# A change to a kernel

A Trainium2 kernel in raw Bass. Each change is traced through the code before it is run; then its result is given, and at the end why.

## The inputs

The reference program's inputs, by name, type and shape:

~~~text
x: float32 [16, 64, 128]
ctx_1024: float32 [16, 1601, 128]
mask_BxS2_bk0: bool [16, 1601]
L0_xattn_Wq: float32 [128, 1024]
L0_xattn_Wkv: float32 [128, 2048]
L0_xattn_Wo: float32 [1024, 128]
L0_xattn_ln1_w: float32 [128]
L0_xattn_ln1_b: float32 [128]
L0_xattn_ln2_w: float32 [128]
L0_xattn_ln2_b: float32 [128]
L0_attn_norm_w: float32 [128]
L0_attn_norm_b: float32 [128]
L0_attn_W_in: float32 [128, 256]
L0_attn_W_gate: float32 [128, 256]
L0_attn_W_dt: float32 [256, 256]
L0_attn_b_dt: float32 [256]
L0_attn_W_B: float32 [256, 16]
L0_attn_W_C: float32 [256, 16]
L0_attn_A_log: float32 [256, 16]
L0_attn_W_out: float32 [256, 128]
L0_ffn_g1: float32 [128]
L0_ffn_g2: float32 [128]
L0_ffn_Wq: float32 [128, 128]
L0_ffn_Wkc: float32 [32, 128]
L0_ffn_Wvc: float32 [32, 128]
L0_ffn_Wo: float32 [128, 128]
L0_ffn_Wr: float32 [8, 128]
L0_ffn_expert_bias: float32 [8]
L0_ffn_sW1: float32 [128, 128]
L0_ffn_sW2: float32 [128, 128]
L0_ffn_sW3: float32 [128, 128]
L0_ffn_eW1: float32 [8, 128, 128]
L0_ffn_eW2: float32 [8, 128, 128]
L0_ffn_eW3: float32 [8, 128, 128]
L1_xattn_g1: float32 [128]
L1_xattn_b1: float32 [128]
L1_xattn_g2: float32 [128]
L1_xattn_b2: float32 [128]
L1_xattn_Wq: float32 [128, 1024]
L1_xattn_Wkv: float32 [128, 2048]
L1_xattn_Wout: float32 [1024, 128]
L1_attn_in_proj_w: float32 [512, 128]
L1_attn_conv_w: float32 [256, 1, 4]
L1_attn_conv_b: float32 [256]
L1_attn_A_log: float32 [4]
L1_attn_dt_w: float32 [4, 256]
L1_attn_dt_b: float32 [4]
L1_attn_B_w: float32 [256, 256]
L1_attn_C_w: float32 [256, 256]
L1_attn_D: float32 [4]
L1_attn_ln_w: float32 [256]
L1_attn_ln_b: float32 [256]
L1_attn_out_proj_w: float32 [128, 256]
L1_ffn_w_gate: float32 [352, 128]
L1_ffn_w_up: float32 [352, 128]
L1_ffn_w_down: float32 [128, 352]
~~~

## The kernel

This version passes the check below. Parts that the changes do not touch are left out, as marked.

~~~python
from contextlib import ExitStack
import numpy as np
import concourse.bass as bass
from concourse import mybir
F32 = mybir.dt.float32
F16 = mybir.dt.float16
BF16 = mybir.dt.bfloat16
U8 = mybir.dt.uint8
U32 = mybir.dt.uint32
I32 = mybir.dt.int32
ALU = mybir.AluOpType
ACT = mybir.ActivationFunctionType
AX = mybir.AxisListType
P = 128
B, L, D = 16, 64, 128
TOK = B * L
NT = TOK // P
PAIRS = B // 2
S = 1601
# ... lines 20 to 24 left out
HL = H * L
# ... lines 26 to 29 left out
FT = -(-FI // P)
# ... lines 31 to 38 left out
    def __init__(self, eng, sem, base=0):
        self.eng, self.sem, self.base, self.n = eng, sem, base, 0
# ... lines 41 to 79 left out
def constants(nc, glob, name):
    ident, fold = glob["ident"], glob["fold"]
    made = glob["sem"](f"{name}_made")
    with nc.Block() as block:
        @block.gpsimd
        def _(pool):
            pool.memset(ident[:, :], 0.0).then_inc(made, 1)
            pool.wait_ge(made, 1)
            pool.affine_select(out=ident[:, :], in_=ident[:, :], compare_op=ALU.not_equal, fill=1.0, base=0,
                               pattern=[[-1, P]], channel_multiplier=1).then_inc(made, 1)
            pool.wait_ge(made, 2)
            pool.affine_select(out=fold[:, :], in_=ident[:, :], compare_op=ALU.not_equal, fill=-1.0, base=-(P - 1),
                               pattern=[[0, P]], channel_multiplier=1).then_inc(made, 1)
            pool.wait_ge(made, 3)
def cross_attention(nc, glob, name, ctx_dram, mask_dram, w_dram):
    masked = mask_dram is not None
    ident, fold, xres = glob["ident"], glob["fold"], glob["xres"]
    with ExitStack() as st:
        def sb(n, shape, dt=F32):
            return st.enter_context(nc.sbuf_tensor(f"{name}_{n}", shape, dt))
        def sem(n):
            return glob["sem"](f"{name}_{n}")
        psum = st.enter_context(nc.psum_tensor(f"{name}_psum", [P, 8, 512], F32))
# ... lines 103 to 107 left out
        vec = sb("vec", [P, 4])
# ... lines 109 to 160 left out
        def halves(pool, n):
# ... lines 162 to 166 left out
            pool.tensor_tensor(x16[:, 1, :, :], xt[:, :, :], x16[:, 0, :, :], ALU.subtract).then_inc(x16_ready, 1)
# ... lines 168 to 229 left out
        with ExitStack() as pre:
            def tmp(n, shape, dt=F32):
                return pre.enter_context(nc.sbuf_tensor(f"{name}_{n}", shape, dt))
# ... lines 233 to 268 left out
            with nc.Block() as block:
                @block.sync
                def _(sp):
                    q, kv, o = w_dram["Wq"], w_dram["Wkv"], w_dram["Wo"]
                    for k, n in enumerate(("w1", "b1", "w2", "b2")):
                        sp.dma_start(vec[:, k:k + 1], w_dram[n].rearrange("(d o) -> d o", o=1)).then_inc(vec_in, 16)
# ... lines 275 to 332 left out
                def _(act):
                    for n in range(N_PREP):
                        if n in by_act:
                            act.wait_ge(prep_ready, n + 1)
                            out, src = copy_of(n, by_act[n])
                            act.activation(out, src, ACT.Copy).then_inc(prep_act, 1)
                        elif n == LATX:
                            act.wait_ge(prep_ready, n + 1)
                            act.activation(latT_hi[:, :], slot_of(n), ACT.Copy).then_inc(latT_hi_ready, 1)
                        elif n in halved:
                            act.wait_ge(prep_ready, n + 1)
                            k = halved[n] - 1
                            act.activation(heads_of(qk_hi[k // 2], 8 * (k % 2)), by_heads(n), ACT.Copy).then_inc(qk_hi_ready, 1)
                            if k == 1:
                                act.wait_ge(lnT_ready, 1)
                                act.activation(lnT_hi[:, :], lnT[:, :], ACT.Copy).then_inc(lnT_hi_ready, 1)
                @block.gpsimd
                def _(pool):
# ... lines 351 to 364 left out
                    pool.tensor_tensor(lat_lo[:, 0, :, :], latx[:, :, :], lat_hi[:, 0, :, :], ALU.subtract).then_inc(lat16_ready, 1)
                @block.vector
                def _(v):
# ... lines 368 to 400 left out
                    v.tensor_tensor(latT_lo[:, :], slot_of(LATX), latT_hi[:, :], ALU.subtract).then_inc(latT_lo_ready, 1)
                    for n in halved:
                        k = halved[n] - 1
                        v.wait_ge(qk_hi_ready, k + 1)
                        v.tensor_tensor(heads_of(qk_lo[k // 2], 8 * (k % 2)), by_heads(n), heads_of(qk_hi[k // 2], 8 * (k % 2)),
                                        ALU.subtract).then_inc(qk_lo_ready, 1)
                        if k == 1:
                            v.wait_ge(lnT_hi_ready, 1)
                            v.tensor_tensor(lnT_lo[:, :], lnT[:, :], lnT_hi[:, :], ALU.subtract).then_inc(prep_done, 1)
# ... lines 410 to 412 left out
        attention_loop(nc, glob, name, st, sb, sem, psum, locals(), mask_dram, context_stats, context_normal)
# ... lines 414 to 418 left out
def attention_loop(nc, glob, name, st, sb, sem, psum, held, mask_dram, context_stats, context_normal):
    ident, xres = glob["ident"], glob["xres"]
# ... lines 421 to 424 left out
    NC_ = HL // P
# ... lines 426 to 531 left out
        def ready(self, item, bank=1):
            return 2 * (base_items(self.i, self.par, self.first, 0) + self.index[item]) + 1 + bank
        def free(self, item, bank=1):
# ... lines 535 to 540 left out
        def ready(self, item, bank=1):
# ... lines 542 to 564 left out
    def queries_part(a, bank, aux, q, k):
        src = aux[:, 512 * bank:512 * bank + 512].rearrange("p (c h k l) -> p c h k l", h=2, k=2, l=L)[:, :, :, k, :]
        c = (a % 2) * (NC_ // 2) + bank * (NC_ // 4)
        if k == 0:
            dst = q[a // 2][0][:, c:c + NC_ // 4, :].rearrange("p c (h l) -> p c h l", l=L)
        else:
            dst = q[:, (a // 2) * HL + c * P:(a // 2) * HL + (c + NC_ // 4) * P].rearrange("p (c h l) -> p c h l", h=2, l=L)
# ... lines 572 to 586 left out
    with nc.Block() as block:
# ... lines 588 to 800 left out
        def _(act):
            def parts(at, item):
# ... lines 803 to 809 left out
                for bank in range(2):
# ... lines 811 to 813 left out
                    high, src = queries_part(a, bank, at.place(item), q_hi, 0)
                    act.activation(high, src, ACT.Copy, scale=Q_UNIT).then_inc(hi_ready, 1)
            def probabilities(u, at):
# ... lines 817 to 824 left out
                act.activation(p_hi[r][rows, :], score[r][rows, :], ACT.Exp, scale=SCORE_UNIT, **bias).then_inc(p_hi_ready, 1)
                act.activation(score[r][rows, :], score[r][rows, :], ACT.Exp, scale=SCORE_UNIT, **bias).then_inc(p32_ready, 1)
# ... lines 827 to 830 left out
            def body(at):
# ... lines 832 to 838 left out
                act.activation(sum_c[:, 0:8, at.par, :], acc[0].rearrange("p (h l) -> p h l", l=L), ACT.Copy).then_inc(sum_out, 1)
            every(act, before, body)
        @block.gpsimd
        def _(pool):
            def low(whole, lo, hi):
                return pool.tensor_tensor(lo, whole, hi, ALU.subtract)
            def later_high(at):
# ... lines 846 to 848 left out
                for half in range(2):
                    for s in range(2):
                        dst, src = later_part(s, q_hi, half)
                        pool.tensor_copy(dst, src).then_inc(hi_ready, 2)
# ... lines 853 to 939 left out
        def _(v):
# ... lines 941 to 949 left out
            def consume(at, item):
                kind, a = item
                aux = at.place(item)
                if kind == "q":
                    for bank in range(2):
                        v.wait_ge(hi_ready, at.n * HI_PARTS + 2 * a + bank + 1)
                        (hi, src), (lo, _) = (queries_part(a, bank, aux, q, 0) for q in (q_hi, q_lo))
                        v.scalar_tensor_tensor(lo, src, Q_UNIT, hi, ALU.mult, ALU.subtract).then_inc(aux_free, 1)
# ... lines 958 to 981 left out
                elif kind == "turn":
# ... lines 983 to 987 left out
                    v.tensor_tensor(shift_rows[:, :, 0, :], shift[:, :, :], turned, ALU.subtract)
                    v.tensor_tensor(shift[:, :, :], shift[:, :, :], turned, ALU.subtract).then_inc(aux_free, 2)
                    v.wait_ge(aux_free, at.free(item))
                    v.tensor_tensor(shift_rows[:, :, 1, :], shift[:, :, :], shift_rows[:, :, 0, :], ALU.subtract).then_inc(shift_ready, 1)
# ... lines 992 to 1019 left out
            def body(at):
                for u in range(STEPS):
                    j, r = u // 2, u % RING
                    rows = slice(0, TAIL if j == CT else P)
                    v.wait_ge(p32_ready, at.half + u + 1)
                    v.tensor_tensor(p_lo[r][rows, :], score[r][rows, :], p_hi[r][rows, :], ALU.subtract).then_inc(p_lo_ready, 1)
# ... lines 1026 to 1058 left out
def selective_scan(nc, glob, w):
    name, ident, xres = "ssm", glob["ident"], glob["xres"]
    DI, N = 256, 16
# ... lines 1062 to 1064 left out
    CW = TOK // HALVES
    with ExitStack() as st:
        def sb(n, shape, dt=F32):
            return st.enter_context(nc.sbuf_tensor(f"{name}_{n}", shape, dt))
        def sem(n):
            return glob["sem"](f"{name}_{n}")
        psum = st.enter_context(nc.psum_tensor(f"{name}_psum", [P, 8, 512], F32))
        slot = [psum[:, 2 * k:2 * k + 2, :].rearrange("p a b -> p (a b)") for k in range(4)]
        vec, b_dt = sb("vec", [P, 2]), sb("b_dt", [P, KH])
# ... lines 1074 to 1080 left out
        xnT = sb("xnT", [P, TOK])
        gate, dt, dtz = ([sb(f"{n}{k}", [P, TOK]) for k in range(KH)] for n in ("gate", "dt", "dtz"))
        pick, bc = sb("pick", [2 * N, N, P]), sb("bc", [2 * N, TOK])
        bc_dram = glob["bc_dram"]
        c_row = [sb(f"c_row{q}", [P, TOK]) for q in range(2)]
        state = [[sb(f"state{q}{k}", [P, TOK]) for k in range(KH)] for q in range(2)]
        read = [[sb(f"read{q}{k}", [P, TOK]) for k in range(KH)] for q in range(2)]
        drive = [sb(f"drive{k}", [P, TOK]) for k in range(KH)]
        b_wide, drive_p = sb("b_wide", [P, TOK]), sb("drive_p", [P, TOK])
# ... lines 1090 to 1102 left out
        decay = [psum[:, 6 + c, :] for c in range(HALVES)]
        def half(c):
            return slice(c * CW, (c + 1) * CW)
# ... lines 1106 to 1118 left out
        with nc.Block() as block:
            @block.sync
            def _(sp):
# ... lines 1122 to 1126 left out
                for k, n in enumerate(("norm_w", "norm_b")):
                    sp.dma_start(vec[:, k:k + 1], w[n].rearrange("(d o) -> d o", o=1)).then_inc(vec_in, 16)
# ... lines 1129 to 1134 left out
                for s in range(N):
                    if s > 1:
                        sp.wait_ge(read_ready, (s - 1) * KH)
                    if s % 2 == 0 and s + 2 < N:
                        if s:
                            sp.wait_ge(drive_p_ready, s // 2)
                        sp.dma_start(b_wide[:, :], bc_dram[s + 2:s + 3, :].to_broadcast([P, TOK])).then_inc(b_in, 16)
                    sp.dma_start(c_row[s % 2][:, :], bc_dram[N + s:N + s + 1, :].to_broadcast([P, TOK])).then_inc(c_in[s % 2], 16)
# ... lines 1143 to 1160 left out
            def _(pe):
                def product(dst, parts, made):
                    for c in range(HALVES):
                        for n, (a, b) in enumerate(parts):
                            ins = pe.matmul(dst[:, half(c)], a, b[:, half(c)], start=n == 0, stop=n == len(parts) - 1)
                    ins.then_inc(made, 1)
# ... lines 1167 to 1184 left out
                for k in range(KH):
                    product(slot[1 + k], [(W_fold[:, k * P:(k + 1) * P], xnT)], dt_made)
                product(slot[3][0:2 * N, :], [(W_fold[:, DI:WIDE], xnT)], bc_made)
                for k in range(KH):
                    if k == 1:
                        pe.wait_ge(dt_exp, 1)
                    product(slot[k], [(W_in[:, k * P:(k + 1) * P], xnT)], z_made)
                def rows(o):
# ... lines 1193 to 1198 left out
                    product(b_row, [(pick[:, o.s, :], bc)], b_ready)
# ... lines 1200 to 1207 left out
                for k in range(KH):
                    pe.wait_ge(dtz_ready, k + 1)
                    product(slot[k], [(W_gate[:, k * P:(k + 1) * P], xnT)], gate_made)
# ... lines 1211 to 1226 left out
            def _(act):
                act.activation(pick[:, :, :], ident[0:2 * N, 0:N].unsqueeze(2).to_broadcast([2 * N, N, P]), ACT.Copy).then_inc(pick_ready, 1)
                act.wait_ge(in_turned, 1)
                act.activation(W_inT[:, :], slot[2][:, 0:DI], ACT.Copy).then_inc(inT_ready, 1)
# ... lines 1231 to 1233 left out
                act.activation(W_fold[:, :], slot[3][:, 0:WIDE], ACT.Copy).then_inc(fold_ready, 1)
                act.wait_ge(vec_in, 48)
                act.wait_ge(turned, 1)
                act.activation(xnT[:, :], slot[0], ACT.Identity, scale=vec[:, 0:1], bias=vec[:, 1:2]).then_inc(xnT_ready, 1)
# ... lines 1238 to 1241 left out
                act.activation(bc[:, :], slot[3][0:2 * N, :], ACT.Copy).then_inc(bc_ready, 1)
# ... lines 1243 to 1247 left out
                def body(o):
                    for k in range(KH):
                        if o.first:
                            act.wait_ge(dt_ready, k + 1)
                        for c in range(HALVES):
                            if not (o.first and k == 0):
                                act.wait_ge(state_ready, o.states(k, c - 1))
                            act.activation(decay[c], dt[k][:, half(c)], ACT.Exp, scale=A[:, k, o.s:o.s + 1]).then_inc(decay_ready, 1)
                    if o.first:
                        for k in range(KH):
                            act.wait_ge(gate_made, k + 1)
                            act.activation(gate[k][:, :], slot[k], ACT.Copy).then_inc(gate_copied, 1)
# ... lines 1260 to 1264 left out
            def _(v):
# ... lines 1266 to 1268 left out
                for x, r in ((xn, r2), (u, r1)):
                    for t in range(NT):
                        ins = v.tensor_scalar(x[:, t, :], xres[:, t, :], mv[:, t, 0:1], r[:, t:t + 1], ALU.subtract, ALU.mult)
# ... lines 1272 to 1314 left out
def expert_block(nc, glob, w):
    name, ident, xres = "moe", glob["ident"], glob["xres"]
    NE, TOP, NH, DK = 8, 2, 4, 32
    Q, K4, VR, O, UP, GATED, DOWN = 0, 1, 2, 3, 4, 4 + 1 + NE, 4 + 2 * (1 + NE)
    NW = 4 + 3 * (1 + NE)
    GT = 4
    GROUPS = NT // GT
    WR = DK + NE
    WT_ITEMS = [range(0, UP)] + [range(k, min(k + 8, NW)) for k in range(UP, NW, 8)]
    with ExitStack() as st:
        def sb(n, shape, dt=F32):
            return st.enter_context(nc.sbuf_tensor(f"{name}_{n}", shape, dt))
        def sem(n):
            return glob["sem"](f"{name}_{n}")
# ... lines 1329 to 1334 stand in the diff
        r1, r2 = roots[:, 0, :], roots[:, 1, :]
        u, nx, xf = sb("u", [P, NT, D]), sb("nx", [P, NT, D]), sb("xf", [P, NT, D])
        nxT, qT, k4T, xfT = (sb(n, [P, TOK]) for n in ("nxT", "qT", "k4T", "xfT"))
        vals = sb("vals", [P, NT, 2, DK])
        mxs, sums = ([sb(f"{n}{g}", [P, GT, NH]) for g in range(GROUPS)] for n in ("mxs", "sums"))
        less, probs = ([sb(f"{n}{g}", [P, GT, NH, L]) for g in range(GROUPS)] for n in ("less", "probs"))
        probsT = [sb(f"probsT{g}", [P, GT, NH // 2, P]) for g in range(GROUPS)]
        heads_outT = [sb(f"heads_outT{g}", [P, GT * P]) for g in range(GROUPS)]
        lg, rw = sb("lg", [P, NT, NE]), sb("rw", [P, NT, NE])
        col = [sb(f"col{k}", [P, NT]) for k in range(4)]
        best, place = sb("best", [P, NT, 8]), sb("place", [P, NT, 8], U32)
        placef, eq = sb("placef", [P, NT, TOP]), [sb(f"eq{k}", [P, NT, NE]) for k in range(TOP)]
# ... lines 1347 to 1353 stand in the diff
            sem(n) for n in ("q_made", "k_made", "v_made", "q_ready", "k_ready", "v_ready", "s_made", "less_ready", "exp_ready", "probs_ready",
                             "pT_made", "pT_ready", "ho_made", "ho_ready", "o_made", "x1_ready"))
        pT_ready_v = sem("pT_ready_v")
        (xf_ready, xf_turned, xfT_ready, lg_made, lg_read, rw_less, rw_exp, top_less, top_exp, comb_ready) = (
# ... lines 1358 to 1363 stand in the diff
            @block.sync
            def _(sp):
                sp.dma_start(W[:, Q, :], w["Wq"]).then_inc(heads_in, 16)
                for h in range(NH):
                    sp.dma_start(W[DK * h:DK * h + DK, K4, :], w["Wkc"]).then_inc(heads_in, 16)
                sp.dma_start(W[0:DK, VR, :], w["Wvc"]).then_inc(heads_in, 16)
                sp.dma_start(W[DK:WR, VR, :], w["Wr"]).then_inc(heads_in, 16)
                sp.dma_start(W[:, O, :], w["Wo"]).then_inc(heads_in, 16)
                for k, n in enumerate(("g1", "g2")):
                    sp.dma_start(vec[:, k:k + 1], w[n].rearrange("(d o) -> d o", o=1)).then_inc(heads_in, 16)
                for at, s, e, loaded in ((UP, "sW1", "eW1", up_in), (GATED, "sW3", "eW3", gated_in), (DOWN, "sW2", "eW2", down_in)):
                    sp.dma_start(W[:, at, :], w[s]).then_inc(loaded, 16)
                    sp.dma_start(W[:, at + 1:at + 1 + NE, :], w[e].rearrange("e f d -> f e d")).then_inc(loaded, 16)
                sp.dma_start(bias_r[:, :], w["expert_bias"].rearrange("(o e) -> o e", o=1).to_broadcast([P, NE])).then_inc(bias_in, 16)
            HEADS_IN = 16 * (2 + 1 + NH + 3)
# ... lines 1379 to 1386 stand in the diff
                    for c in range(2):
                        cols = slice(c * 512, c * 512 + 512)
                        ins = pe.matmul(dst[:, cols], lhs, rhs[:, cols], start=True, stop=True)
                    ins.then_inc(made, 1)
                def weights(n, dst):
                    for k, j in enumerate(WT_ITEMS[n]):
                        rows = WR if j == VR else P
                        ins = pe.transpose(dst[:, k * P:k * P + rows], W[0:rows, j, :], ident[0:rows, 0:rows])
# ... lines 1395 to 1403 left out
                pe.wait_ge(wt_ready, 1)
                pe.wait_ge(nxT_ready, 1)
                product(slot[2], WT[:, Q, :], nxT, q_made)
                product(slot[3], WT[:, K4, :], nxT, k_made)
# ... lines 1408 to 1410 left out
                for t in range(NT):
                    for b in range(2):
                        own = slice(t * P + L * b, t * P + L * b + L)
                        for h in range(NH):
                            r = slice(DK * h, DK * h + DK)
                            ins = pe.matmul(psum[L * b:L * b + L, h, t * L:(t + 1) * L], qT[r, own], k4T[r, own], start=True, stop=True)
                ins.then_inc(s_made, 1)
                for t in range(NT):
                    for b in range(2):
                        for r in (slice(0, L), slice(L, P)):
                            ins = pe.matmul(slot[2][r, (2 * t + b) * DK:(2 * t + b + 1) * DK], nxT[:, t * P + L * b:t * P + L * b + L], WT[:, VR, 0:DK],
                                            start=True, stop=True)
                ins.then_inc(v_made, 1)
                for n in range(1, len(WT_ITEMS)):
# ... lines 1425 to 1427 left out
                    if n > 2:
                        pe.wait_ge(wt_ready, n - 1)
# ... lines 1430 to 1437 left out
                def values(g):
                    pe.wait_ge(wt_ready, len(WT_ITEMS))
                    pe.wait_ge((pT_ready, pT_ready_v)[g], 1)
                    for t in range(GT):
                        for b in range(2):
                            for h in range(NH):
                                r = slice(L * (h % 2), L * (h % 2) + L)
                                ins = pe.matmul(psum[DK * h:DK * h + DK, 4 + g, t * P + L * b:t * P + L * b + L], vals[r, g * GT + t, b, :],
                                                probsT[g][r, t, h // 2, L * b:L * b + L], start=True, stop=True)
                    ins.then_inc(ho_made, 1)
                def project(g):
                    pe.wait_ge(ho_ready, g + 1)
                    for t in range(GT):
                        ins = pe.matmul(psum[:, 6 + g, t * P:(t + 1) * P], heads_outT[g][:, t * P:(t + 1) * P], WT[:, O, :], start=True, stop=True)
                    ins.then_inc(o_made, 1)
                turn(0)
                values(0)
                turn(1)
                project(0)
                values(1)
                project(1)
# ... lines 1459 to 1491 stand in the diff
                    items = WT_ITEMS[n]
                    act.wait_ge(wt_made, n + 1)
                    if n == 0:
                        act.activation(WT[:, 0:VR, :].rearrange("p j d -> p (j d)"), src[:, 0:VR * P], ACT.Copy)
                        act.activation(WT[:, VR, 0:WR], src[:, VR * P:VR * P + WR], ACT.Copy)
                        act.activation(WT[:, O, :], src[:, O * P:(O + 1) * P], ACT.Copy).then_inc(wt_ready, 1)
                    else:
                        act.activation(WT[:, items[0]:items[-1] + 1, :].rearrange("p j d -> p (j d)"), src[:, 0:len(items) * P], ACT.Copy).then_inc(wt_ready, 1)
                def exps(g):
                    act.wait_ge(less_ready, g + 1)
                    act.activation(less[g][:, :, :, :], less[g][:, :, :, :], ACT.Exp, scale=float(1.0 / np.sqrt(np.float32(DK)))).then_inc(exp_ready, 1)
                weights(0, slot[0])
                act.wait_ge(turned, 1)
                act.activation(nxT[:, :], slot[1], ACT.Copy, scale=vec[:, 0:1]).then_inc(nxT_ready, 1)
                act.wait_ge(q_made, 1)
                act.activation(qT[:, :], slot[2], ACT.Copy).then_inc(q_ready, 1)
                act.wait_ge(v_made, 1)
                act.activation(vals[:, :, :, :].rearrange("p t b d -> p (t b d)"), slot[2][:, 0:2 * NT * DK], ACT.Copy).then_inc(v_ready, 1)
# ... lines 1510 to 1512 left out
                for n in range(2, len(WT_ITEMS)):
                    weights(n, slot[2 + n % 2])
                act.wait_ge(pT_made, 1)
                act.activation(probsT[0][:, :, :, :].rearrange("p t k c -> p (t k c)"), slot[0], ACT.Copy).then_inc(pT_ready, 1)
                for g in range(GROUPS):
# ... lines 1518 to 1524 stand in the diff
                        act.activation(rw[:, :, :], lg[:, :, :], ACT.Exp).then_inc(rw_exp, 1)
                        act.wait_ge(top_less, 1)
                        act.activation(col[1][:, :], col[0][:, :], ACT.Exp).then_inc(top_exp, 1)
                    act.wait_ge(up_made, e + 1)
# ... lines 1529 to 1534 stand in the diff
                normal_stats(v, steps, xres, stats, mv)
                twice_normal(v, steps, mv, roots, rt, rv, RMS_EPS)
                for t in range(NT):
                    ins = v.tensor_scalar(nx[:, t, :], xres[:, t, :], mv[:, t, 0:1], r2[:, t:t + 1], ALU.subtract, ALU.mult)
                ins.then_inc(norm_ready, 1)
                for t in range(NT):
                    steps.mark(v.tensor_scalar(u[:, t, :], xres[:, t, :], mv[:, t, 0:1], r1[:, t:t + 1], ALU.subtract, ALU.mult))
# ... lines 1542 to 1545 left out
                for g in range(GROUPS):
                    steps.link(v.tensor_reduce(mxs[g][:, :, :], scores(g), AX.X, ALU.max))
                    v.tensor_tensor(less[g][:, :, :, :], scores(g), mxs[g][:, :, :].unsqueeze(3).to_broadcast(blocks), ALU.subtract).then_inc(less_ready, 1)
# ... lines 1549 to 1555 left out
                for g in range(GROUPS):
                    v.wait_ge(o_made, g + 1)
                    part = u[:, g * GT:(g + 1) * GT, :].rearrange("p t d -> p (t d)")
                    v.tensor_tensor(part, part, psum[:, 6 + g, :], ALU.add).then_inc(x1_ready, 1)
# ... lines 1560 to 1563 left out
                steps.link(v.scalar_tensor_tensor(rv[:, 0, :], rv[:, 0, :], RMS_EPS, var, ALU.add, ALU.add))
                rsqrt(v, steps, r1, rv[:, 0, :], rt[:, 0, :])
                for t in range(NT):
                    ins = v.tensor_scalar(xf[:, t, :], u[:, t, :], r1[:, t:t + 1], None, ALU.mult)
                ins.then_inc(xf_ready, 1)
                wide = [P, NT, NE]
# ... lines 1570 to 1578 stand in the diff
                        v.wait_ge(res_ready, 1)
                        res = xres[:, :, :].rearrange("p t d -> p (t d)")
                        v.tensor_tensor(res, res, slot[2], ALU.add).then_inc(added, 1)
                        return
                    v.wait_ge(added, e)
                    for t in range(NT):
# ... lines 1585 to 1590 stand in the diff
                v.wait_ge(lg_made, 1)
                v.wait_ge(bias_in, 16)
                logits = slot[3][:, 0:NT * NE].rearrange("p (t e) -> p t e", e=NE)
                v.tensor_tensor(lg[:, :, :], logits, bias_r[:, :].unsqueeze(1).to_broadcast(wide), ALU.add).then_inc(lg_read, 1)
                v.wait_ge(lg_read, 1)
                steps.link(v.tensor_reduce(col[0][:, :], lg[:, :, :], AX.X, ALU.max))
                v.tensor_tensor(lg[:, :, :], lg[:, :, :], col[0][:, :].unsqueeze(2).to_broadcast(wide), ALU.subtract).then_inc(rw_less, 1)
# ... lines 1598 to 1606 left out
                v.tensor_tensor(col[0][:, :], best[:, :, 1], best[:, :, 0], ALU.subtract).then_inc(top_less, 1)
# ... lines 1608 to 1614 left out
                steps.link(v.reciprocal(col[2][:, :], col[2][:, :]))
                steps.link(v.tensor_tensor(col[3][:, :], col[1][:, :], col[2][:, :], ALU.mult))
                for k in range(TOP):
                    steps.mark(v.tensor_tensor(eq[k][:, :, :], eq[k][:, :, :], col[2 + k][:, :].unsqueeze(2).to_broadcast(wide), ALU.mult))
                steps.wait()
# ... lines 1620 to 1629 stand in the diff
    for g in (1, 2):
        r = slice(32 * g, 32 * g + 32)
        steps.mark(v.tensor_tensor(rest[r, :], src[r, :], parts[r, :], ALU.subtract))
    steps.wait()
    for g in (1, 2):
        r = slice(32 * g, 32 * g + 32)
        ins = steps.mark(v.tensor_copy(parts[r, :], rest[r, :]))
    steps.wait()
    r = slice(64, 96)
    steps.link(v.tensor_tensor(rest[r, :], rest[r, :], parts[r, :], ALU.subtract))
    v.tensor_copy(parts[r, :], rest[r, :]).then_inc(ready, 1)
def state_space_block(nc, glob, w, w_next):
    name, ident, xres = "ssd", glob["ident"], glob["xres"]
    DI, NH, DC = 256, 4, 4
    KH = DI // P
    IN, OUT, BW, CW = 0, 4, 6, 10
    NW = 14
    DW = NW * P
    PR = NT // 2
    with ExitStack() as st:
        def sb(n, shape, dt=F32):
            return st.enter_context(nc.sbuf_tensor(f"{name}_{n}", shape, dt))
        def sem(n):
            return glob["sem"](f"{name}_{n}")
        psum = st.enter_context(nc.psum_tensor(f"{name}_psum", [P, 8, 512], F32))
        slot = [psum[:, 2 * k:2 * k + 2, :].rearrange("p a b -> p (a b)") for k in range(4)]
        W, WT, dtw, dtwT = sb("W", [P, NW, P]), sb("WT", [P, NW, P]), sb("dtw", [NH, DI]), sb("dtwT", [P, KH, NH])
# ... lines 1657 to 1659 left out
        until, after, unseen = sb("until", [P, P]), sb("after", [P, P]), sb("unseen", [P, P])
        stats, mv = sb("stats", [P, NT, 6]), sb("mv", [P, NT, 2])
        r1, rt, rv = (sb(n, [P, NT]) for n in ("r1", "rt", "rv"))
        u, uT = sb("u", [P, NT, D]), sb("uT", [P, TOK])
        xc, xs, zs = ([sb(f"{n}{k}", [P, TOK]) for k in range(KH)] for n in ("xc", "xs", "zs"))
        bT, cT = ([sb(f"{n}{k}", [P, TOK]) for k in range(KH)] for n in ("bT", "cT"))
# ... lines 1666 to 1671 left out
        yl, yg = ([sb(f"{n}{k}", [P, TOK]) for k in range(KH)] for n in ("yl", "yg"))
        DOWN = 2 * FT * D
        WB = (DOWN + FI) // FBLOCK
        Wall = sb("Wall", [P, DOWN + FI])
# ... lines 1676 to 1680 left out
        turned_at = (psum[:, 1, :], psum[:, 3, :], psum[:, 5, :])
        (matrices_in, vectors_in, steps_v, steps_p, masks_ready, norm_ready, wt_made, wt_ready, turned, uT_ready, x_made, z_made, conv_steps,
         conv_ready, xs_ready, zs_ready, b_made, c_made, bc_ready_a, bc_ready_v, dt_made, dneg_ready, dt_exp, dt_ln, A_exp) = (
            sem(n) for n in ("matrices_in", "vectors_in", "steps_v", "steps_p", "masks_ready", "norm_ready", "wt_made", "wt_ready", "turned", "uT_ready", "x_made",
# ... lines 1685 to 1691 left out
        def place(t, h):
            k = ((h % 2) * 2 + t) * 2 + h // 2
            return slice(k * P, k * P + P)
        with nc.Block() as block:
            @block.sync
            def _(sp):
# ... lines 1698 to 1705 left out
                for dst, n in ((ln_w, "ln_w"), (ln_b, "ln_b")):
                    sp.dma_start(dst[:, :], w[n].rearrange("(k p) -> p k", p=P), allow_slow_non_contiguous=True).then_inc(vectors_in, 16)
                for dst, n in ((dt_b, "dt_b"), (A, "A_log"), (skip, "D")):
                    sp.dma_start(dst[:, :], w[n].rearrange("(o h) -> o h", o=1).to_broadcast([P, NH])).then_inc(vectors_in, 16)
# ... lines 1710 to 1714 left out
                sp.dma_start(Wall[:, DOWN:DOWN + FI], w_next["w_down"]).then_inc(next_in, 16)
# ... lines 1716 to 1735 left out
            def _(pe):
# ... lines 1737 to 1750 left out
                def product(dst, parts, made):
                    for c in range(2):
                        cols = slice(c * 512, c * 512 + 512)
                        for n, (a, b) in enumerate(parts):
                            ins = pe.matmul(dst[:, cols], a, b[:, cols], start=n == 0, stop=n == len(parts) - 1)
                    ins.then_inc(made, 1)
                keep_clock(pe, slot[3], ident, 5)
                pe.wait_ge(wt_ready, 3)
                pe.wait_ge(uT_ready, 1)
                product(slot[3], [(WT[:, IN, :], uT)], x_made)
                product(slot[0], [(WT[:, IN + 1, :], uT)], x_made)
                product(slot[1], [(WT[:, IN + 2, :], uT)], z_made)
                product(slot[2], [(WT[:, IN + 3, :], uT)], z_made)
                pe.wait_ge(xs_ready, 2)
                for m in range(KH):
                    product(slot[(3, 0)[m]], [(WT[:, BW + 2 * m + k, :], xs[k]) for k in range(KH)], b_made)
                pe.wait_ge(zs_ready, 2)
                for m in range(KH):
                    product(slot[(1, 2)[m]], [(WT[:, CW + 2 * m + k, :], xs[k]) for k in range(KH)], c_made)
# ... lines 1770 to 1794 left out
                def pairs(n):
# ... lines 1796 to 1799 left out
                    for t in range(2):
                        cols = slice((2 * n + t) * P, (2 * n + t + 1) * P)
                        for h in range(NH):
                            r = slice(L * (h % 2), L * (h % 2) + L)
                            ins = pe.matmul(slot[3][:, place(t, h)], bT[h // 2][r, cols], cT[h // 2][r, cols], start=True, stop=True)
                    ins.then_inc(g_made, 1)
                def outputs(n):
# ... lines 1807 to 1811 left out
                    for t in range(2):
                        for h in range(NH):
                            ins = pe.matmul(psum[:, 2 * (n % 2), t * DI + h * L:t * DI + (h + 1) * L], mix[n % 2][:, place(t, h)],
# ... lines 1815 to 1829 left out
                for t in range(FT):
                    ins = pe.transpose(turned_at[2][0:FWIDTH[t], t * P:(t + 1) * P], Wall[:, DOWN + t * P:DOWN + t * P + FWIDTH[t]], ident[:, :])
# ... lines 1832 to 1841 left out
                for t in range(NT):
                    for k in range(KH):
                        ins = pe.matmul(slot[0][:, t * P:(t + 1) * P], yg[k][:, t * P:(t + 1) * P], WT[:, OUT + k, :], start=k == 0, stop=k == KH - 1)
                ins.then_inc(out_made, 1)
            @block.scalar
            def _(act):
# ... lines 1848 to 1850 left out
                act.activation(WT[:, 0:6, :].rearrange("p j d -> p (j d)"), slot[0][:, 0:6 * P], ACT.Copy).then_inc(wt_ready, 1)
                act.activation(dtwT[:, :, :].rearrange("p k h -> p (k h)"), slot[0][:, 6 * P:6 * P + KH * NH], ACT.Copy).then_inc(wt_ready, 1)
                act.wait_ge(turned, 1)
                act.activation(uT[:, :], slot[2], ACT.Copy).then_inc(uT_ready, 1)
# ... lines 1855 to 1861 left out
                act.activation(bT[0][:, :], slot[3], ACT.Copy).then_inc(bc_ready_a, 1)
                act.wait_ge(c_made, 1)
                act.activation(cT[0][:, :], slot[1], ACT.Copy).then_inc(bc_ready_a, 1)
# ... lines 1865 to 1868 left out
                for g in range(2):
                    act.wait_ge(xtok_made, g + 1)
                    act.activation(xtok[:, 4 * g:4 * g + 4, :, :].rearrange("p t h c -> p (t h c)"), slot[g], ACT.Copy).then_inc(xtok_ready, 1)
# ... lines 1872 to 1877 left out
                act.activation(gateT[:, :], turned_at[0][:, 0:FI], ACT.Copy)
                act.activation(upT[:, :], turned_at[1][:, 0:FI], ACT.Copy)
                for t in range(FT):
                    ins = act.activation(downT[0:FWIDTH[t], t, :], turned_at[2][0:FWIDTH[t], t * P:(t + 1) * P], ACT.Copy)
                ins.then_inc(wq_out, 1)
                for k in range(KH):
                    act.wait_ge(y_turned, k + 1)
                    act.activation(yl[k][:, :], slot[2 + k], ACT.Identity, scale=ln_w[:, k:k + 1], bias=ln_b[:, k:k + 1]).then_inc(yl_ready, 1)
            @block.vector
            def _(v):
# ... lines 1888 to 1892 left out
                for t in range(NT):
                    ins = v.tensor_scalar(u[:, t, :], xres[:, t, :], mv[:, t, 0:1], r1[:, t:t + 1], ALU.subtract, ALU.mult)
                ins.then_inc(norm_ready, 1)
                v.wait_ge(wt_made, 2)
                v.tensor_copy(WT[:, BW:NW, :].rearrange("p j d -> p (j d)"), slot[1]).then_inc(wt_ready, 1)
                v.wait_ge(vectors_in, VECTORS_IN)
                for k in range(KH):
                    v.wait_ge(x_made, k + 1)
                    src = slot[(3, 0)[k]].rearrange("p (b l) -> p b l", l=L)
                    dst = xc[k][:, :].rearrange("p (b l) -> p b l", l=L)
                    steps.link(v.tensor_scalar(dst, src, conv_w[:, k, DC - 1:DC], None, ALU.mult))
                    for s in range(1, DC):
                        ins = v.scalar_tensor_tensor(dst[:, :, s:L], src[:, :, 0:L - s], conv_w[:, k, DC - 1 - s:DC - s], dst[:, :, s:L], ALU.mult, ALU.add)
# ... lines 1906 to 1934 left out
                for half in range(2):
                    ts = slice(4 * half, 4 * half + 4)
# ... lines 1937 to 1939 left out
                def sums(n):
# ... lines 1941 to 1943 left out
                    v.tensor_tensor(yt[:, 2 * n:2 * n + 2, :].rearrange("p t c -> p (t c)"), psum[:, 2 * (n % 2), :],
# ... lines 1945 to 1960 left out
                for t in range(NT):
                    ins = v.tensor_scalar(yn[:, t, :], yt[:, t, :], mv[:, t, 0:1], r1[:, t:t + 1], ALU.subtract, ALU.mult)
# ... lines 1963 to 1970 left out
def quantize(v, steps, x, big, xn, scale, rinv):
    shape = list(x.shape)
    steps.link(v.tensor_reduce(scale, x, AX.X, ALU.max, apply_absolute_value=True))
    steps.link(v.tensor_scalar(scale, scale, 1.0 / 6.0, 1e-12, ALU.mult, ALU.max))
    steps.link(v.reciprocal(rinv, scale))
# ... lines 1976 to 1980 left out
    steps.link(v.tensor_tensor(xn, xn, big, ALU.subtract))
    return v.tensor_tensor(x, xn, scale.unsqueeze(2).to_broadcast(shape), ALU.mult)
def fp4_block(nc, glob):
    name, ident, xres = "fp4", glob["ident"], glob["xres"]
# ... lines 1985 to 1989 left out
    HB = max(GT * FI, UT * D) // FBLOCK
    with ExitStack() as st:
        def sb(n, shape, dt=F32):
            return st.enter_context(nc.sbuf_tensor(f"{name}_{n}", shape, dt))
        def sem(n):
            return glob["sem"](f"{name}_{n}")
        psum = st.enter_context(nc.psum_tensor(f"{name}_psum", [P, 8, 512], F32))
        slot = [psum[:, 2 * k:2 * k + 2, :].rearrange("p a b -> p (a b)") for k in range(4)]
# ... lines 1998 to 2001 left out
        scale, rinv = sb("scale", [P, HB]), sb("rinv", [P, HB])
        act_gate = [sb(f"act_gate{k}", [P, FI]) for k in range(2)]
        h, hT = sb("h", [P, NT, FI]), [sb(f"hT{k}", [P, FT, P]) for k in range(2)]
        (steps_v, u_ready, u_turned, uT_ready, gate_made, up_made, gate_ready, h_ready, hq_ready, h_turned, hT_ready, out_made) = (
            sem(n) for n in ("steps_v", "u_ready", "u_turned", "uT_ready", "gate_made", "up_made", "gate_ready", "h_ready", "hq_ready",
                             "h_turned", "hT_ready", "out_made"))
        with nc.Block() as block:
            @block.tensor
            def _(pe):
                def turn(g):
                    pe.wait_ge(u_ready, g + 1)
                    for t in range(UT):
                        ins = pe.transpose(psum[:, 4 + g, t * P:(t + 1) * P], u[:, g * UT + t, :], ident[:, :])
                    ins.then_inc(u_turned, 1)
                def up(t):
# ... lines 2017 to 2021 left out
                    pe.matmul(psum[:, 2 * (t % 2), 0:FI], left, gateT[:, :], start=True, stop=True).then_inc(gate_made, 1)
                    pe.matmul(psum[:, 2 * (t % 2) + 1, 0:FI], left, upT[:, :], start=True, stop=True).then_inc(up_made, 1)
                def down(t):
                    if t % GT == 0:
                        pe.wait_ge(hq_ready, t // GT + 1)
                    if t > 1:
                        pe.wait_ge(hT_ready, t - 1)
                    for k in range(FT):
                        ins = pe.transpose(psum[0:FWIDTH[k], 4 + t % 2, k * P:(k + 1) * P], h[:, t, k * P:k * P + FWIDTH[k]], ident[:, :])
                    ins.then_inc(h_turned, 1)
                def product(t):
                    pe.wait_ge(hT_ready, t + 1)
                    for k in range(FT):
                        ins = pe.matmul(slot[3][:, t * P:(t + 1) * P], hT[t % 2][0:FWIDTH[k], k, :], downT[0:FWIDTH[k], k, :],
                                        start=k == 0, stop=k == FT - 1)
                    ins.then_inc(out_made, 1)
# ... lines 2038 to 2051 left out
            def _(act):
                def turned(g):
                    act.wait_ge(u_turned, g + 1)
                    act.activation(uT[g][:, :], psum[:, 4 + g, :], ACT.Copy).then_inc(uT_ready, 1)
                turned(0)
                for t in range(NT):
# ... lines 2058 to 2062 left out
                    act.activation(act_gate[t % 2][:, :], psum[:, 2 * (t % 2), 0:FI], ACT.Silu).then_inc(gate_ready, 1)
                for t in range(NT):
# ... lines 2065 to 2068 left out
                    act.activation(hT[t % 2][0:FREST, FT - 1, :], psum[0:FREST, 4 + t % 2, (FT - 1) * P:FT * P], ACT.Copy).then_inc(hT_ready, 1)
            @block.vector
            def _(v):
# ... lines 2072 to 2084 left out
                for t in range(NT):
                    v.wait_ge(gate_ready, t + 1)
                    v.wait_ge(up_made, t + 1)
                    v.tensor_tensor(h[:, t, :], act_gate[t % 2][:, :], psum[:, 2 * (t % 2) + 1, 0:FI], ALU.mult).then_inc(h_ready, 1)
# ... lines 2089 to 2094 left out
def perceiver(nc, ins, out):
    with ExitStack() as ctx:
        taken = []
        glob = {"sem": lambda n: taken.append(nc.alloc_semaphore(n)) or taken[-1]}
        for n, shape in (("ident", [P, P]), ("fold", [P, P]), ("xres", [P, NT, D])):
            glob[n] = ctx.enter_context(nc.sbuf_tensor(n, shape, F32))
        xres = glob["xres"]
        glob["bc_dram"] = nc.dram_tensor("ssm_bc_rows", (32, TOK), F32, kind="Internal").ap()
        glob["kept_rows"] = nc.dram_tensor("context_rows", (B, P, 2, KT, D), F16, kind="Internal").ap()
        x_in, x_out = glob["sem"]("x_in"), glob["sem"]("x_out")
# ... lines 2105 to 2129 left out
        for n, shape in (("gateT", [P, FI]), ("upT", [P, FI]), ("downT", [P, FT, D])):
            glob[n] = ctx.enter_context(nc.sbuf_tensor(f"fp_{n}", shape, F32))
# ... lines 2132 to 2144 left out
    arrays, ins = {}, {}
# ... lines 2146 to 2148 left out
        ins[name] = nc.dram_tensor(f"in_{name}", a.shape, mybir.dt.from_np(a.dtype), kind="ExternalInput").ap()
# ... lines 2150 to 2153 left out
~~~

## The check

Each version is built for the chip and then run in the instruction-level simulator with its race detector on. The run must end, and the outputs must be finite and agree with the reference within bounds. A version can fail by a data race, a semaphore race, a deadlock, NaN or inf, wrong values, a read of memory that it has not written, or a refusal by the build. The simulator fills memory that was never written with NaN and refuses most reads of bytes that still belong to an earlier tile. The race detector takes semaphore waits and drains, with what follows from them, as order. Queue order serves between TensorE's matmuls and transposes, except in the row-tile case below; on another engine it does not order a compute instruction's write after an earlier compute instruction's read, whatever the distance. It also counts as data races, when nothing orders them, two engines on one PSUM bank and 32-partition quadrant, reads included; two matmuls from different row tiles of one tiling mode into one bank and quadrant; and two Pool instructions in which different Q7 cores both read or both write the same 16 partitions, the cores being counted from each operand's start partition. A wait on an engine's compute instruction covers its earlier compute instructions. Most reads of SBUF or PSUM bytes last written under another tensor's name are refused, padding included.

## Change 1, to the kernel above

~~~diff
--- before.py
+++ after.py
@@ -1329,6 +1329,7 @@
         psum = st.enter_context(nc.psum_tensor(f"{name}_psum", [P, 8, 512], F32))
         slot = [psum[:, 2 * k:2 * k + 2, :].rearrange("p a b -> p (a b)") for k in range(4)]
         W, WT = sb("W", [P, NW, D]), sb("WT", [P, NW, D])
+        W_hi, W_lo = (sb(n, [P, NW - UP, D], F16) for n in ("W_hi", "W_lo"))
         vec, bias_r = sb("vec", [P, 2]), sb("bias_r", [P, NE])
         stats, mv = sb("stats", [P, NT, 6]), sb("mv", [P, NT, 2])
         roots, rt, rv = (sb(n, [P, 2, NT]) for n in ("roots", "rt", "rv"))
@@ -1347,7 +1348,10 @@
         number, numberf = sb("number", [P, NE], I32), sb("numberf", [P, NE])
         comb = sb("comb", [P, NT, NE])
         act_a = [sb(f"act_a{k}", [P, TOK]) for k in range(2)]
-        hid = [sb(f"hid{k}", [P, TOK]) for k in range(2)]
+        HIDDEN = 3
+        LATE = HIDDEN - 1
+        hid, hid_hi, hid_lo = ([sb(f"{n}{k}", [P, TOK], dt) for k in range(HIDDEN)] for n, dt in (("hid", F32), ("hid_hi", F16), ("hid_lo", F16)))
+        xf_hi, xf_lo = sb("xf_hi", [P, TOK], F16), sb("xf_lo", [P, TOK], F16)
         (counted, heads_in, up_in, gated_in, down_in, bias_in, steps_v, norm_ready, turned, wt_made, wt_ready, nxT_ready) = (
             sem(n) for n in ("counted", "heads_in", "up_in", "gated_in", "down_in", "bias_in", "steps_v", "norm_ready", "turned", "wt_made", "wt_ready", "nxT_ready"))
         (q_made, k_made, v_made, q_ready, k_ready, v_ready, s_made, less_ready, exp_ready, probs_ready, pT_made, pT_ready, ho_made, ho_ready, o_made, x1_ready) = (
@@ -1358,6 +1362,8 @@
             sem(n) for n in ("xf_ready", "xf_turned", "xfT_ready", "lg_made", "lg_read", "rw_less", "rw_exp", "top_less", "top_exp", "comb_ready"))
         (up_made, gated_made, silu_ready, hid_ready, down_made, added, res_ready) = (
             sem(n) for n in ("up_made", "gated_made", "silu_ready", "hid_ready", "down_made", "added", "res_ready"))
+        W_hi_ready, W_lo_ready, xf_hi_ready, xf_lo_ready, hid_hi_ready, hid_lo_ready = (
+            sem(n) for n in ("W_hi_ready", "W_lo_ready", "xf_hi_ready", "xf_lo_ready", "hid_hi_ready", "hid_lo_ready"))
         def scores(g):
             return psum[:, 0:NH, g * GT * L:(g + 1) * GT * L].rearrange("p h (t c) -> p t h c", c=L)
         with nc.Block() as block:
@@ -1379,8 +1385,21 @@
             @block.gpsimd
             def _(pool):
                 pool.iota(number[:, :], pattern=[[1, NE]], base=0, channel_multiplier=0).then_inc(counted, 1)
+                for n in range(1, len(WT_ITEMS)):
+                    k = slice(WT_ITEMS[n][0], WT_ITEMS[n][-1] + 1)
+                    k16 = slice(k.start - UP, k.stop - UP)
+                    pool.wait_ge(wt_ready, n + 1)
+                    pool.tensor_copy(W_hi[:, k16, :], WT[:, k, :]).then_inc(W_hi_ready, 1)
+                    pool.wait_ge(W_hi_ready, n)
+                    pool.tensor_tensor(W_lo[:, k16, :], WT[:, k, :], W_hi[:, k16, :], ALU.subtract).then_inc(W_lo_ready, 1)
                 pool.wait_ge(x1_ready, GROUPS)
                 pool.tensor_tensor(xres[:, :, :], xres[:, :, :], u[:, :, :], ALU.add).then_inc(res_ready, 1)
+                for e in range(NE + 1):
+                    pool.wait_ge(hid_hi_ready, e + 1)
+                    if e >= HIDDEN:
+                        pool.wait_ge(down_made, e - HIDDEN + 1)
+                    h = e % HIDDEN
+                    pool.tensor_tensor(hid_lo[h][:, :], hid[h][:, :], hid_hi[h][:, :], ALU.subtract).then_inc(hid_lo_ready, 1)
             @block.tensor
             def _(pe):
                 def product(dst, lhs, rhs, made):
@@ -1459,33 +1478,53 @@
                 keep_clock(pe, slot[1], ident, 28)
                 pe.wait_ge(xf_ready, 1)
                 for t in range(NT):
-                    ins = pe.transpose(slot[0][:, t * P:(t + 1) * P], xf[:, t, :], ident[:, :])
+                    ins = pe.transpose(slot[3][:, t * P:(t + 1) * P], xf[:, t, :], ident[:, :])
                 ins.then_inc(xf_turned, 1)
                 keep_clock(pe, slot[1], ident, 5)
-                pe.wait_ge(xfT_ready, 1)
+                pe.wait_ge(xf_hi_ready, 1)
+                pe.wait_ge(W_lo_ready, len(WT_ITEMS) - 1)
+                def expert(dst, at, made):
+                    at = at - UP
+                    cols = [slice(c * 512, c * 512 + 512) for c in range(2)]
+                    for c in cols:
+                        pe.matmul(dst[:, c], W_hi[:, at, :], xf_hi[:, c], start=True, stop=False)
+                    for c in cols:
+                        pe.matmul(dst[:, c], W_lo[:, at, :], xf_hi[:, c], start=False, stop=False)
+                    if at == 0:
+                        pe.wait_ge(xf_lo_ready, 1)
+                    for c in cols:
+                        ins = pe.matmul(dst[:, c], W_hi[:, at, :], xf_lo[:, c], start=False, stop=True)
+                    ins.then_inc(made, 1)
                 def down(e):
-                    pe.wait_ge(hid_ready, e + 1)
+                    pe.wait_ge(hid_lo_ready, e + 1)
                     if e == 1:
                         pe.wait_ge(lg_read, 1)
                     if e > 1:
                         pe.wait_ge(added, e - 1)
+                    h_hi, h_lo = hid_hi[e % HIDDEN], hid_lo[e % HIDDEN]
+                    w_hi, w_lo = (x[:, DOWN - UP + e, :] for x in (W_hi, W_lo))
                     for t in range(NT):
-                        ins = pe.matmul(slot[2 + e % 2][:, t * P:(t + 1) * P], hid[e % 2][:, t * P:(t + 1) * P], WT[:, DOWN + e, :], start=True, stop=True)
+                        out, tokens = slot[2 + e % 2][:, t * P:(t + 1) * P], slice(t * P, (t + 1) * P)
+                        pe.matmul(out, h_hi[:, tokens], w_hi, start=True, stop=False)
+                        pe.matmul(out, h_hi[:, tokens], w_lo, start=False, stop=False)
+                        ins = pe.matmul(out, h_lo[:, tokens], w_hi, start=False, stop=True)
                     ins.then_inc(down_made, 1)
                 for e in range(NE + 1):
                     if e:
                         pe.wait_ge(silu_ready, e)
-                    product(slot[0], WT[:, UP + e, :], xfT, up_made)
+                    expert(slot[0], UP + e, up_made)
                     if e:
                         pe.wait_ge(hid_ready, e)
-                    product(slot[1], WT[:, GATED + e, :], xfT, gated_made)
+                    expert(slot[1], GATED + e, gated_made)
                     if e == 0:
+                        pe.wait_ge(xfT_ready, 1)
                         for t in range(NT):
                             ins = pe.matmul(slot[3][:, t * NE:(t + 1) * NE], xfT[:, t * P:(t + 1) * P], WT[:, VR, DK:WR], start=True, stop=True)
                         ins.then_inc(lg_made, 1)
-                    else:
-                        down(e - 1)
-                down(NE)
+                    elif e >= LATE:
+                        down(e - LATE)
+                for e in range(NE + 1 - LATE, NE + 1):
+                    down(e)
             @block.scalar
             def _(act):
                 def weights(n, src):
@@ -1518,7 +1557,13 @@
                     act.wait_ge(ho_made, g + 1)
                     act.activation(heads_outT[g][:, :], psum[:, 4 + g, :], ACT.Copy).then_inc(ho_ready, 1)
                 act.wait_ge(xf_turned, 1)
-                act.activation(xfT[:, :], slot[0], ACT.Copy, scale=vec[:, 1:2]).then_inc(xfT_ready, 1)
+                act.activation(xf_hi[:, :], slot[3], ACT.Copy, scale=vec[:, 1:2]).then_inc(xf_hi_ready, 1)
+                act.activation(xfT[:, :], slot[3], ACT.Copy, scale=vec[:, 1:2]).then_inc(xfT_ready, 1)
+                def high(e):
+                    act.wait_ge(hid_ready, e + 1)
+                    if e >= HIDDEN:
+                        act.wait_ge(down_made, e - HIDDEN + 1)
+                    act.activation(hid_hi[e % HIDDEN][:, :], hid[e % HIDDEN][:, :], ACT.Copy).then_inc(hid_hi_ready, 1)
                 for e in range(NE + 1):
                     if e == 1:
                         act.wait_ge(rw_less, 1)
@@ -1529,6 +1574,9 @@
                     if e > 1:
                         act.wait_ge(hid_ready, e - 1)
                     act.activation(act_a[e % 2][:, :], slot[0], ACT.Silu).then_inc(silu_ready, 1)
+                    if e:
+                        high(e - 1)
+                high(NE)
             @block.vector
             def _(v):
                 steps = Steps(v, steps_v)
@@ -1570,9 +1618,9 @@
                 def hidden(e):
                     v.wait_ge(silu_ready, e + 1)
                     v.wait_ge(gated_made, e + 1)
-                    if e > 1:
-                        v.wait_ge(down_made, e - 1)
-                    v.tensor_tensor(hid[e % 2][:, :], act_a[e % 2][:, :], slot[1], ALU.mult).then_inc(hid_ready, 1)
+                    if e >= HIDDEN:
+                        v.wait_ge(hid_lo_ready, e - HIDDEN + 1)
+                    v.tensor_tensor(hid[e % HIDDEN][:, :], act_a[e % 2][:, :], slot[1], ALU.mult).then_inc(hid_ready, 1)
                 def add(e):
                     v.wait_ge(down_made, e + 1)
                     if e == 0:
@@ -1585,6 +1633,8 @@
                         ins = v.scalar_tensor_tensor(xres[:, t, :], slot[2 + e % 2][:, t * P:(t + 1) * P], comb[:, t, e - 1:e], xres[:, t, :],
                                                      ALU.mult, ALU.add)
                     ins.then_inc(added, 1)
+                v.wait_ge(xf_hi_ready, 1)
+                v.scalar_tensor_tensor(xf_lo[:, :], slot[3], vec[:, 1:2], xf_hi[:, :], ALU.mult, ALU.subtract).then_inc(xf_lo_ready, 1)
                 hidden(0)
                 v.wait_ge(counted, 1)
                 steps.mark(v.tensor_copy(numberf[:, :], number[:, :]))
@@ -1620,10 +1670,12 @@
                 v.tensor_tensor(comb[:, :, :], eq[0][:, :, :], eq[1][:, :, :], ALU.add).then_inc(comb_ready, 1)
                 for e in range(1, NE + 1):
                     hidden(e)
-                    if e == 2:
+                    if e == LATE + 1:
                         v.wait_ge(comb_ready, 1)
-                    add(e - 1)
-                add(NE)
+                    if e >= LATE:
+                        add(e - LATE)
+                for e in range(NE + 1 - LATE, NE + 1):
+                    add(e)
                 v.wait_ge(added, NE + 1)
 def three_parts(v, steps, src, parts, rest, high, ready):
     v.wait_ge(high, 1)
~~~

### Trace

1. Hunks in order.
 - 1329: fp16 `W_hi`, `W_lo`, `[P, NW - UP, D]`.
 - 1347: `HIDDEN = 3`, `LATE = 2`; three `hid`, `hid_hi`, `hid_lo` buffers; `xf_hi`, `xf_lo` in fp16.
 - 1358: six semaphores.
 - 1379 (Pool): splits WT items 1 to 4 into high and low parts; makes `hid_lo` per expert.
 - 1459 (PE): transposes of `xf` move from `slot[0]` to `slot[3]` (banks 6, 7); `expert` and `down` use three fp16 products; `down` lags by 2.
 - 1518 (ACT): reads `slot[3]` for `xf_hi`, then for `xfT`; adds `high(e)`.
 - 1529: calls `high`.
 - 1570 (DVE): `hidden` uses three buffers and waits `hid_lo_ready`.
 - 1585: `xf_lo` is made from `slot[3]`.
 - 1620: `add` lags by 2.

2. Does the added space fit? NW = 31 and UP = 4, so `W_hi` and `W_lo` take 27·128·2 = 6912 B each. One more `hid` takes 4096 B, six fp16 hidden buffers 12288 B, and the xf pair 4096 B. That is 34304 B more per partition. The large printed tensors before the change (W, WT, u, nx, xf, four transposed token tensors, scores, probabilities, act_a, hid) come to about 105 KiB. The total is near 140 KiB plus small ones, well below the roughly 208 KiB usable.

3. Are the operands legal? Pool's new instructions touch only SBUF: `WT`, `W_hi`, `W_lo`, `hid`, `hid_hi`, `hid_lo`. The new matmuls have fp16 on both sides and write fp32 PSUM. `xf_lo` has one PSUM tensor input, one SBUF tensor input and a pointer scalar in `vec`. All start at partition 0. Nothing here is refused on the printed rules.

4. Can the Pool split stall the attention half? `WT_ITEMS` is 0–3, 4–11, 12–19, 20–27, 28–30, so five items. Pool waits `wt_ready` at 2, 3, 4, 5 before it reaches `x1_ready`. PE's `values` already waits `wt_ready` at 5, and that precedes `o_made` and `x1_ready`, so the count arrives without Pool. The lines that copy item 1 (near 1510) are left out. Each `W_lo` follows `pool.wait_ge(W_hi_ready, n)`. PE waits `W_lo_ready` at 4, which covers both parts: Pool's waits put each `W_hi` before its `W_lo`.

5. Is `slot[3]` free when the transposes overwrite it? Banks 6 and 7 last held `project(0)` and `project(1)`. DVE reads them with `v.tensor_tensor(part, part, psum[:, 6 + g, :], ALU.add)`. The later `ins.then_inc(xf_ready, 1)` is on a DVE compute instruction after both, and a wait on an engine's compute instruction covers its earlier compute instructions. PE waits `xf_ready` at 1, so this closes. `slot[0]` is next written by `expert(slot[0], UP, up_made)`; `values(0)` waits `pT_ready`, after the printed `probsT[0]` copy out of it.

6. Who reads `slot[3]` after `xf_turned`? ACT runs:
 `act.wait_ge(xf_turned, 1)`
 `act.activation(xf_hi[:, :], slot[3], ...).then_inc(xf_hi_ready, 1)`
 `act.activation(xfT[:, :], slot[3], ...).then_inc(xfT_ready, 1)`.
 DVE runs:
 `v.wait_ge(xf_hi_ready, 1)`
 `v.scalar_tensor_tensor(xf_lo[:, :], slot[3], vec[:, 1:2], xf_hi[:, :], ...).then_inc(xf_lo_ready, 1)`.
 When `xf_hi_ready` becomes 1, DVE may start on banks 6 and 7 across all four quadrants. ACT issues the `xfT` read of the same banks and quadrants at that same point.

7. Does anything order those two reads? For ACT first, DVE would need a wait on `xfT_ready`; the only printed wait on it is PE's, before the logits. For DVE first, ACT would need a wait on `xf_lo_ready` before `xfT`; the only printed wait on that is PE's inside `expert` at `at == 0`. The `xf_hi_ready` wait covers only the first ACT read. The diff shows the ACT lines adjacent, and the DVE wait and read adjacent, so no omitted line between them can hold a wait. An earlier DVE wait cannot supply the order either, since `xfT` comes after `xf_hi` on ACT and only `xfT_ready` or later ACT signals report its completion.

8. Are two reads harmless? The Trainium skill's PSUM page says that ScalarE and VectorE on one bank and quadrant together raise `PSUM_COLLISION`, read against read included, and that the colliding readers mostly get wrong data. The check counts this as a data race. Each read covers 1024 columns, in both banks, so the overlap is not a corner. The suspicion stands.

9. Does PE later conflict with these readers? The logits matmuls into `slot[3]` come after `xf_lo_ready` at 1 (in the first `expert`) and after `xfT_ready` at 1. Both readers are finished by then, so only the ACT and DVE pair is open.

10. Hidden ring. At e = 0 `hidden(0)` writes `hid[0]`; `high(0)` runs on ACT after silu(1); Pool makes `hid_lo[0]`. At e = 2 PE reaches `down(0)` on `hid_lo_ready` at 1, which ACT's `high(0)` in its trip 1 has made possible. At e = 3 `hidden(3)` rewrites `hid[0]` after `hid_lo_ready` at 1, which also covers ACT's read through `hid_hi_ready`. `high(3)` rewrites `hid_hi[0]` after `down_made` at 1, covering PE's and Pool's reads. Pool rewrites `hid_lo[0]` under the same wait. At the last trip, e = 8, `down(6)`, then `down(7)` and `down(8)` drain; `high(8)` waits `down_made` at 6, which `down(5)` gives at e = 7. No cycle.

11. Down and add. `down(1)` writes `slot[3]` after `lg_read` at 1. `down(2)` rewrites `slot[2]` after `added` at 1. DVE runs `add(0)` at e = 2 after `hidden(2)`, while PE's `down(2)` is at e = 4, so the count arrives. `comb_ready` is awaited at e = 3, before `add(1)`, the first user of `comb`. `added` reaches 9 at the end.

12. Numerics. High·high, low·high and high·low are summed in one group per output. In `expert` each of the two column halves has its own bank and one start; in `down` each token block finishes before the next starts. The dropped low·low term is small, and no wrong sum follows from this order.

13. Weighing. Space, legality, rings, lags and accumulation close. The one open place is step 7: ACT's `xfT` read and DVE's `xf_lo` read of banks 6 and 7 have no order on any schedule, and they come before the expert loop's new work. The race detector is expected to report a PSUM bank conflict there first.

Verdict before the run: it fails with a data race (chance of passing: 4 in 100).

### Result

The version failed with a data race.

~~~text
PsumBankConflict: PSUM bank conflict (core 0): DVE READ(moe_psum) and the earlier Activation READ(moe_psum) both use PSUM bank 6, partitions 0-31, and nothing orders them: the earlier instruction is Activation instruction #1119 and engine DVE is only synchronized with Activation instructions through #1118.
Prior Instruction I-15099 : ACT Activation out=[dt.float32@moe_xfT_set:[[1024, 128], [1, 1024]]] in=[dt.float32@moe_psum_set+3072:[[4096, 128], [1, 1024]], 0, dt.float32@moe_vec_set+1:[[2, 128], [1, 1]], 0] func=ActivationFunctionType.Copy  update:S[moe_xfT_ready]++1
Current Instruction I-15287 : DVE TensorScalarPtr wait:S[moe_xf_hi_ready]>=1 out=[dt.float16@moe_xf_lo_set:[[1024, 128], [1, 1024]]] in=[dt.float32@moe_psum_set+3072:[[4096, 128], [1, 1024]], dt.float32@moe_vec_set+1:[[2, 128], [1, 1]], dt.float16@moe_xf_hi_set:[[1024, 128], [1, 1024]]] op0=AluOpType.mult reverse0=False op1=AluOpType.subtract reverse1=False apply_transpose=False is_tensor_scalar_addr=False is_scalar_tensor_tensor=True is_tensor_tensor_scan=False negate_second_output=False  update:S[moe_xf_lo_ready]++1
~~~

## Trying a fix

Step 7 of the trace found this fault. ACT #1119 is the `xfT` copy that raises `moe_xfT_ready`; DVE's `xf_lo` waits only `moe_xf_hi_ready` at 1, hence cover through #1118. DVE must wait for ACT's second read of `slot[3]`.

~~~diff
--- before.py
+++ after.py
@@ -1634,5 +1634,5 @@
                                                      ALU.mult, ALU.add)
                     ins.then_inc(added, 1)
-                v.wait_ge(xf_hi_ready, 1)
+                v.wait_ge(xfT_ready, 1)
                 v.scalar_tensor_tensor(xf_lo[:, :], slot[3], vec[:, 1:2], xf_hi[:, :], ALU.mult, ALU.subtract).then_inc(xf_lo_ready, 1)
                 hidden(0)
~~~

`xfT_ready` at 1 covers the `xfT` copy and, before it on ACT, the `xf_hi` copy, so both the bank order and DVE's input `xf_hi` are safe. ACT waits for nothing between the two copies, and PE's wait on `xf_lo_ready` still gets its count, so no cycle arises. Space and counts do not change. A fault hidden in left-out lines, or the fp16 products exceeding the bounds, remains the small risk. Chance of passing: 90 in 100.

The patched version passed the check.

The run confirms that waiting on `xfT_ready` removes the conflict with no second fault; it was not run on a chip. This cures it by a real order. DVE no longer makes `xf_lo` while ACT makes `xfT`; that overlap of the two reads of `slot[3]` was the fault itself. "DVE must wait for ACT's second read" is too strong: as step 7 says, ACT could instead wait on `xf_lo_ready` before `xfT`, the other place to mend.

## Why change 1 failed

Two engines on one PSUM bank and quadrant with nothing to order them conflict even when both only read, as ACT's `xfT` copy and DVE's `xf_lo` did here; the check states this, and so does the Trainium skill's PSUM page. Before the change, ACT alone read the transposed `xf`, once, from `slot[0]`, and DVE had no read of it to order.

On a chip the skill page gives `PSUM_COLLISION`, status 1004, and mostly wrong data for colliding readers. A chip run of this kernel: not run.

The trace in hindsight. Steps 6 to 8 decided it, and they hold. Step 4 leaned on left-out lines for item 1's copy, and step 2's total was an estimate. The patched version keeps the ring, the lag and the fp16 products, so its pass agrees with steps 10 to 12 for the simulator. Step 9's order also remains there.

To carry over. When a change adds an access to a PSUM bank on another engine, check that it is ordered against every read and write of the same bank and quadrant by the first engine, in one direction or the other, and not only against the one that signals.
